# A change to a kernel

A Trainium2 kernel in raw Bass. Each change is traced through the code before it is run; then its result is given, and at the end why.

## The inputs

From the reference program:

~~~python
kernel_name = 'mk_xattn_ffn_d2_seqx_r8_8dd846'
~~~

The reference program's inputs, by name, type and shape:

~~~text
x: float32 [8, 128, 128]
ctx_1024: float32 [8, 77, 128]
L0_ffn_q_w: float32 [128, 128]
L0_ffn_q_b: float32 [128]
L0_ffn_k_w: float32 [128, 64]
L0_ffn_k_b: float32 [64]
L0_ffn_v_w: float32 [128, 64]
L0_ffn_v_b: float32 [64]
L0_ffn_o_w: float32 [128, 128]
L0_ffn_o_b: float32 [128]
L0_ffn_router_w: float32 [128, 8]
L0_ffn_router_b: float32 [8]
L0_ffn_w1: float32 [8, 128, 256]
L0_ffn_b1: float32 [8, 256]
L0_ffn_w2: float32 [8, 256, 128]
L0_ffn_b2: float32 [8, 128]
L1_xattn_w_sim: float32 [384]
L1_xattn_b_sim: float32 [1]
L1_xattn_W_qv: float32 [512, 128]
L1_xattn_b_qv: float32 [128]
L1_ffn_Wr: float32 [8, 128]
L1_ffn_W1: float32 [8, 128, 512]
L1_ffn_b1: float32 [8, 512]
L1_ffn_W2: float32 [8, 512, 128]
L1_ffn_b2: float32 [8, 128]
~~~

## The kernel

This version passes the check below. Parts that the changes do not touch are left out, as marked.

~~~python
import concourse.bass as bass
from concourse import mybir
from contextlib import ExitStack
FP32 = mybir.dt.float32
FP32R = mybir.dt.float32r
BF16 = mybir.dt.bfloat16
U32 = mybir.dt.uint32
ALU = mybir.AluOpType
ACT = mybir.ActivationFunctionType
AX = mybir.AxisListType
P = 128
D = 128
S = 128
# ... lines 14 to 32 left out
GROUPS = 4
# ... lines 34 to 36 left out
FRONT = ((0, 2), (2, 2), (4, 4))
BANK_A, BANK_B = (5, 2, 6), (7, 3, 4)
NFRONT = len(FRONT)
# ... lines 40 to 42 left out
MROWS = P
STACKED = 2
PAIR_OF_ONES = 1.0 + 0x3F80 / 2 ** 23
def build(nc, x, ctx_in, q_w, q_b, k_w, k_b, v_w, v_b, o_w, o_b, router_w, router_b, w1, b1, w2, b2,
          w_sim, b_sim, w_qv, b_qv, wr, fw1, fb1, fw2, fb2, out):
    stack = ExitStack()
    with stack:
# ... lines 50 to 102 left out
        DIAG = MROWS + MUSED
        spare = xn[2][:, :, :].rearrange("p b d -> p (b d)")
        msp = spare.bitcast(BF16)[:, 0:2 * LANES * DIAG].rearrange("p (a c) -> p a c", a=2)
        mT = sb("mT", [MROWS, 2, LANES, S], BF16)
        pair1 = sb("pair1", [P, 1])
        selg = sb("selg", [MROWS, GROUPS, S], BF16)
        selg_m = spare[:, LANES * DIAG:LANES * DIAG + MROWS].rearrange("p (g c) -> p g c", g=GROUPS)
        selg_c = sb("selg_c", [MROWS, GROUPS])
# ... lines 111 to 119 left out
        rbo = sb("rbo", [P, E0])
        b1o = sb("b1o", [P, E0, F0])
        iota = sb("iota", [P, E0])
        lg = sb("lg", [P, BATCH, E0])
        ex = sb("ex", [P, BATCH, E0])
        pb = sb("pb", [P, BATCH, E0])
        lg7 = sb("lg7", [P, BATCH, E1])
        power = sb("power", [P, BATCH])
        eps = sb("eps", [P, 1])
        nil = sb("nil", [P, 1])
        t1 = sb("t1", [P, BATCH])
        t2 = sb("t2", [P, BATCH])
        t3 = sb("t3", [P, BATCH])
        top = sb("top", [P, BATCH, 8])
        topi = sb("topi", [P, BATCH, 8], U32)
        topf = sb("topf", [P, BATCH, 2])
        eq = sb("eq", [P, 2, BATCH, E0])
        comb = sb("comb", [P, BATCH, E0])
        combT = sb("combT", [E0, NHALF, T])
        w1s = sb("w1s", [P, E0, F0 * P + F0])
        w1_hi = sb("w1_hi", [D, E0, F0 * P], FP32R)
        w1_lo = sb("w1_lo", [D, E0, F0 * P], FP32R)
        w2s = sb("w2s", [P, E0 * F0, D])
        b2s = sb("b2s", [E0, D])
        wqv = sb("wqv", [D, 4, D])
        bqv = sb("bqv", [P, D])
        bsim = sb("bsim", [P, 1])
        flat = lambda v: v[:, :, :].rearrange("p h t -> p (h t)")
        x3T, x4T, x4_hi, x4_lo, prT = (flat(v) for v in (xT[2], xT[3], ao_hi, ao2, pT[1]))
        hqT, hhT = flat(qk), flat(res1)
        nbm = sb("nbm", [HALF, len(UNITS)])
        bex = sb("bex", [HALF, len(UNITS), S])
        bsum = sb("bsum", [HALF, len(UNITS)])
        brec = sb("brec", [HALF, len(UNITS)])
        batt = sb("batt", [HALF, len(UNITS), S])
        battc = sb("battc", [P, BATCH])
        hcbar = sb("hcbar", [D, BATCH])
        w14 = xn[1]
        x2b = xn[0]
        wrn = sb("wrn", [E1, D])
        wrT = sb("wrT", [D, E1])
        f1s = sb("f1s", [D, F1 * P])
        f1_hi = sb("f1_hi", [D, F1 * P], FP32R)
        f1_lo = sb("f1_lo", [D, F1 * P], FP32R)
        f2s = sb("f2s", [P, F1, D])
        fb2s = sb("fb2s", [P, D])
        ex7 = sb("ex7", [P, BATCH, E1])
        s7 = sb("s7", [P, BATCH])
        n7 = sb("n7", [P, BATCH])
        p7 = sb("p7", [P, BATCH])
        x3b = xn[2]
        ident = sb("ident", [P, P])
        identb = sb("identb", [P, P], BF16)
        selden = sb("selden", [P, P])
        ones = sb("ones", [P, P])
        NROW = E0 * F0 + F1 + 3 + 1 + 1
        R_FB1, R_SIM, R_OB, R_QK = E0 * F0, E0 * F0 + F1, E0 * F0 + F1 + 3, E0 * F0 + F1 + 4
        rows = sb("rows", [NROW, P])
        cols = sb("cols", [P, NROW])
        ps = stack.enter_context(nc.psum_tensor("ps", [P, 8, 512], FP32))
        scratch_q = nc.dram_tensor("scratch_q", (LAT, TERMS, BATCH * S), BF16, kind="Internal").ap()
        scratch_k = nc.dram_tensor("scratch_k", (LAT, TERMS, BATCH * S), BF16, kind="Internal").ap()
        names = """x_in0 x_in1 x_in2 ctx_in0 ctx_in1 ctx_in2 small_in wr_in qkw_in vw_in w1_in w2_in qv_in f_in
            ident_ok identb_ok selden_ok zero_q zero_q1 zero_k zero_v1 ones_v ones_ok wqk_ok
            cols_ps cols_ok wr_ps wr_ok ctxw_ok w2sq_ok w1_split f1_split woT_ps woT_ok obs_ok rwo_ps rwo_ok w1o_ps w1o_ok b1o_ok
            ln0_var ln1_var ln2_var ln3_var ln0_rstd ln1_rstd ln2_rstd ln3_rstd
# ... lines 186 to 192 stand in the diff
            mxT_ps nbm_ok eps_ok power_ok bex_ok batt_ok bT_ps bT_ok hb_ps hb_ok w14_ok x2b_ok qv_ps x3_ok
            x4hi_ok x4lo_ok l7_ps l7_sub ex7_ok p7_ok x3b_ok f1_ps g_ok f2_ps y_ok stored
            dve_step act_step pool_step""".split()
        s = {n: sem(n) for n in names}
        def counter(eng, steps):
            done = [0]
            def did(ins):
                ins.then_inc(steps, 1)
                done[0] += 1
                return done[0]
            def after(n):
                eng.wait_ge(steps, n)
            return did, after
        def halves(h):
            return slice(h * HALF, (h + 1) * HALF)
        def fseqs(u):
            return slice(FRONT[u][0], sum(FRONT[u]))
        def ftoks(u, i=None):
            a, n = FRONT[u]
            return slice(a * S, (a + n) * S) if i is None else slice((a + i) * S, (a + i + 1) * S)
        def front_of(b):
            return next(u for u in range(NFRONT) if b < sum(FRONT[u]))
        def seqs(u):
            return slice(UNITS[u][0], sum(UNITS[u]))
        def toks(u, i=None):
            a, n = UNITS[u]
            return slice(a * S, (a + n) * S) if i is None else slice((a + i) * S, (a + i + 1) * S)
        def through(u, each=1):
            return sum(UNITS[u]) * each
        bank_a, bank_b = (6, 4, 0), (7, 5, 1)
        def sums(k):
            return sum(UNITS[j // E0][1] for j in range(k))
        def wide(t):
            return lambda n: t.unsqueeze(2).to_broadcast([t.shape[0], t.shape[1], n])
        def h1_bank(k, c):
            if k % 2 == 0 or k >= 2 * E0:
                return c
            return (6 if k < E0 else 4) + c
        block = stack.enter_context(nc.Block())
        def stages_of(text):
            found = [w.partition(":") for w in text.split()]
            return [(name, tuple(int(a) for a in args.split(",")) if args else ()) for name, _, args in found]
        plan = stages_of("""
            z_sel:0 z_sel:1 z_wqk z_q:0 z_identb z_mask z_msp z_v:0 z_selg z_den z_q:1 z_v:1 z_v:2 a_q:0 a_q:1 a_q:2 a_q:3 a_v:0 a_v:1 a_k z_const
            warm:20 p1_stats:0 p1_ctx:0 p1_stats:1 p1_norm:0 p1_T:0 warm:4 p1_ctx:1 p1_norm:1 p1_scores:0 p1_T:1 warm:2
            p1_soft:0 p1_pT:0 p1_scores:1 p1_stats:2 p1_av:0 p1_soft:1 p1_ln:0 p1_pT:1 p1_norm:2 p1_norm1:0 setup
            p1_av:1 p1_T2:0 p1_ctx:2 p1_ln:1 p1_qk:0 p1_split:0 p1_T:2 p1_norm1:1 p1_T2:1 p1_v:0
            rows:0 rows:1 p1_qk:1 selg rows:2 rows:3 z_spare
        """)
        LEAD = 6
# ... lines 243 to 254 stand in the diff
            ('den', (2,)): "fold:4 fold:5 w1:3 w1:4",
            ('den', (3,)): "fold:6 fold:7 w1:5",
            ('av', (5, 1)): "w1:6 w1:7 fw1 fb",
            ('s2', (4, 2)): "ctxw:0",
            ('av', (4, 1)): "ctxw:1",
            ('s2', (5, 1)): "ao2:0",
            ('av', (5, 2)): "router:0",
            ('av', (6, 1)): "combine:0",
            ('s2', (7, 0)): "p4_ctx:0",
            ('s2', (7, 2)): "p4_ctx:1",
            ('s2', (7, 3)): "cT:0",
            ('un', (7,)): "m1:0,0,0",
            ('den', (7,)): "m1:0,0,1 b2:0",
        }
        attention = []
        for n in range(-LEAD, steps + 3):
            b, g = n // GROUPS, n % GROUPS
            ahead_b, ahead_g = (n + LEAD) // GROUPS, (n + LEAD) % GROUPS
            if n + LEAD < steps:
                attention.append(("s1", (ahead_b, ahead_g)))
                if ahead_g == GROUPS - 1:
                    attention.append(("msp", (ahead_b,)))
                if ahead_b == 0 and ahead_g == GROUPS - 1:
                    attention.append(("mT", (0,)))
            if 0 <= n < steps:
                attention.append(("s2", (b, g)))
            if n % 2 == 0 and 2 <= n <= steps:
                attention += [("av", (m // GROUPS, m % GROUPS)) for m in (n - 2, n - 1)]
            if g == 0 and b > 0:
                attention.append(("un", (b - 1,)))
            if g == 2 and 0 <= b < BATCH - 1:
                attention += [("mT", (b + 1,)), ("mrow", (b + 1,))]
            if g == 2 and b > 0:
                attention += [("den", (b - 1,)), ("norm", (b - 1,))]
        for stage in attention:
            plan += [stage] + stages_of(meanwhile.get(stage, ""))
        plan += stages_of("""
            m1:0,1,0 gelu:0,0 x2_init:0 acc:0,0 ao2:1 m1:0,1,1 gelu:0,1 m2:0,0 router:1 m1:0,2,0 gelu:0,2
            m1:0,2,1 gelu:0,3 m1:0,3,0 acc:0,1 acc:0,2 m1:0,3,1 m2:0,1 m1:0,4,0 m2:0,2 m1:0,4,1 m2:0,3 gelu:0,4
            combine:1 acc:0,3 m1:0,5,0 m2:0,4 acc:0,4 acc:0,5 m1:0,5,1 m1:0,6,0 x2_init:1 m1:0,6,1 gelu:0,5 cT:1
            m1:0,7,0 m2:0,5 b2:1 m2:0,6 x2b:0 gelu:0,6 m1:0,7,1 acc:0,6 m1:1,0,0 acc:0,7 m1:1,0,1 acc:1,0 gelu:0,7
            gelu:1,0 m1:1,1,0 gelu:1,1 m1:1,1,1 m2:0,7 m2:1,0 gelu:1,2 gelu:1,3 p4_ln:0 acc:1,1 m1:1,2,0 m1:1,2,1
            m1:1,3,0 gelu:1,4 gelu:1,5 m2:1,1 p4_norm:0 m1:1,3,1 m1:1,4,0 m1:1,4,1 m2:1,2 acc:1,2 m1:1,5,0 m2:1,3
            m1:1,5,1 acc:1,3 gelu:1,6 p4_T:0 m2:1,4 acc:1,4 m1:1,6,0 m1:1,6,1 acc:1,5 m1:1,7,0 m2:1,5 m1:1,7,1
            p4_simd:0 m1:2,0,0 m2:1,6 gelu:1,7 p4_sim:0 m1:2,0,1 acc:1,6 m2:1,7 p4_nbm:0 m1:2,1,0 p4_mx:0
            p4_probs:0 gelu:2,0 acc:1,7 m2:2,0 p4_ln:1 p4_exp:0 gelu:2,1 m1:2,1,1 p4_pT:0 m1:2,2,0 m2:2,1 gelu:2,2
            acc:2,0 p4_norm:1 m1:2,2,1 p4_hq:0 gelu:2,3 acc:2,1 p4_hh:0 m1:2,3,0 p4_T:1 gelu:2,4 x2b:1 m1:2,3,1
            m2:2,2 acc:2,2 m1:2,4,0 m1:2,4,1 p4_outd:0 p4_out:0 m1:2,5,0 m2:2,3 m1:2,5,1 acc:2,3 m2:2,4 m1:2,6,0
            gelu:2,5 p5_ln:0 m1:2,6,1 p4_simd:1 gelu:2,6 p4_sim:1 m2:2,5 p4_exp:1 gelu:2,7 m1:2,7,0 p4_mx:1 acc:2,4
            p4_nbm:1 p5_norm:0 p4_probs:1 acc:2,5 acc:2,6 m2:2,6 m1:2,7,1 p5_T:0 p4_pT:1 m2:2,7 acc:2,7 p5_router:0
            p4_ln:2 x2b:2 p4_hh:1 p4_norm:2 p4_hq:1 p5_f1:0,0 p5_f1:0,1 p5_f1:0,2 p4_T:2 p5_exp:0 p4_outd:1
            p4_out:1 p4_sim:2 p4_simd:2 p5_f1:0,3 p5_f2:0,0 p4_exp:2 p5_ln:1 p4_mx:2 p5_f2:0,1 p5_prob:0 p5_T:1
            p5_f2:0,2 p4_pT:2 p5_norm:1 p4_nbm:2 p4_probs:2 p5_router:1 p4_hh:2 p4_hq:2 p5_end:0 p5_exp:1 p5_f2:0,3
            p5_f1:1,0 p4_out:2 p5_f1:1,1 p5_f1:1,2 p5_f1:1,3 p5_T:2 p4_outd:2 p5_ln:2 p5_norm:2 p5_f2:1,0
            p5_router:2 p5_prob:1 p5_f2:1,1 p5_prob:2 p5_exp:2 p5_f1:2,0 p5_end:1 p5_end:2 p5_f1:2,1 p5_f1:2,2
            p5_f1:2,3 p5_f2:2,0 p5_f2:2,1
        """)
        def run(stages):
            for name, args in plan:
                if name in stages:
                    stages[name](*args)
        @block.sync
        def _(sp):
            xv = x.rearrange("b t d -> t b d")
            cv = ctx_in.rearrange("b t d -> t b d")
            for u in range(NFRONT):
                sp.dma_start(x0[:, fseqs(u), :], xv[:, fseqs(u), :]).then_inc(s[f"x_in{u}"], 16)
                sp.dma_start(ctxn[:, fseqs(u), :], cv[:, fseqs(u), :]).then_inc(s[f"ctx_in{u}"], 16)
            sp.dma_start(qw_full[:, :], q_w).then_inc(s["qkw_in"], 16)
            sp.dma_start(wqk[:, LAT:2 * LAT], k_w).then_inc(s["qkw_in"], 16)
            sp.dma_start(wv[:, :], v_w).then_inc(s["vw_in"], 16)
            sp.dma_start(vb[:, :], v_b.partition_broadcast(P)).then_inc(s["vw_in"], 16)
            small = [
                (rows[0:E0 * F0, :], b1.rearrange("e (c p) -> (e c) p", c=F0)),
                (rows[R_FB1:R_FB1 + F1, :], fb1[EID, :].rearrange("(c p) -> c p", c=F1)),
                (rows[R_SIM:R_SIM + 3, :], w_sim.rearrange("(c p) -> c p", c=3)),
                (rows[R_OB:R_OB + 1, :], o_b.rearrange("(a p) -> a p", a=1)),
                (rows[R_QK:R_QK + 1, 0:LAT].rearrange("a (h k) -> a h k", k=KPH),
                 q_b.rearrange("(a h d) -> a h d", a=1, d=HD)[:, :, 0:KPH]),
                (rows[R_QK:R_QK + 1, LAT:2 * LAT], k_b.rearrange("(a p) -> a p", a=1)),
            ]
            for dst, src in small:
                sp.dma_start(dst, src).then_inc(s["small_in"], 16)
            sp.dma_start(bsim[:, :], b_sim.partition_broadcast(P)).then_inc(s["wr_in"], 16)
            sp.dma_start(wrn[:, :], wr).then_inc(s["wr_in"], 16)
            sp.dma_start(wo[:, :], o_w[0:LAT, :]).then_inc(s["w1_in"], 16)
            sp.dma_start(w1s[:, :, 0:F0 * P], w1.rearrange("e p f -> p e f")).then_inc(s["w1_in"], 16)
            sp.dma_start(rw[:, :], router_w).then_inc(s["w1_in"], 16)
            sp.dma_start(rb[:, :], router_b.partition_broadcast(P)).then_inc(s["w1_in"], 16)
# ... lines 344 to 350 stand in the diff
                                 part[0:LAT, q:q + 1, c].to_broadcast([LAT, m, n])).then_inc(s[f"parts_out{u}"], 16)
# ... lines 352 to 357 stand in the diff
                    sp.wait_ge(s["zero_k"], 1)
                else:
                    sp.wait_ge(s["zero_q"], 3)
                    sp.wait_ge(s["qbd_ok"], GROUPS)
                d = slice(c.start - h * T, c.stop - h * T)
                for j in range(LANES):
                    rows_ = slice(ROWS * j, ROWS * j + USED)
                    sq = scratch_q[:, :, c].rearrange("(g j k) r n -> j (k r) g n", g=GROUPS, j=LANES)[j]
# ... lines 366 to 373 stand in the diff
                sp.dma_start(f2s[:, :, :], fw2[EID].rearrange("(c p) d -> p c d", c=F1)).then_inc(s["f_in"], 16)
                sp.dma_start(fb2s[:, :], fb2[EID].partition_broadcast(P)).then_inc(s["f_in"], 16)
            def max_rows(b):
                if b < STACKED:
                    return
                h, i = b // HALF, b % HALF
                sp.wait_ge(s["mT_ok"], b + 1)
                for q in range(PARTS):
                    sp.dma_start(qbd[h][USED + q:USED + q + 1, :, :, i * S:(i + 1) * S],
                                 mT[GROUPS * q:GROUPS * (q + 1), b % 2, :, :]).then_inc(s["mrow_in"], 16)
# ... lines 384 to 390 stand in the diff
            did, after = counter(pool, s["pool_step"])
            a = did(pool.memset(ident[:, :], 0.0))
            after(a)
            pool.affine_select(out=ident[:, :], in_=ident[:, :], compare_op=ALU.not_equal, fill=1.0, base=0,
                               pattern=[[-1, P]], channel_multiplier=1).then_inc(s["ident_ok"], 1)
            pool.memset(eps[:, :], LN_EPS).then_inc(s["eps_ok"], 1)
            def clear(flat):
                n, step = flat.shape[1], 1024
                for i in range(0, n, step):
                    last = pool.memset(flat[:, i:min(n, i + step)], 0)
                return last
            def sel_rows(tile, parts_terms, first):
                a = did(pool.memset(tile.rearrange("p q g c -> p (q g c)").bitcast(U32), 0))
                after(a)
                for q, terms in enumerate(parts_terms):
                    heads = tile[:, q, :, :].rearrange("p g (j c) -> p (g j) c", j=LANES)
                    for r in terms:
                        v = heads[:, :, r:USED:TERMS]
                        last = pool.affine_select(out=v, in_=v, compare_op=ALU.not_equal, fill=1.0, base=-first,
                                                  pattern=[[-KPH, HEADS], [-1, KPH]], channel_multiplier=1)
                last.then_inc(s["selqk_ok"], 1)
            def values(u):
                i, n = FRONT[u][0] % HALF, FRONT[u][1]
                v = vpad[u // 2][:, i:i + n]
                if u < NFRONT - 1:
                    a = did(clear(v.rearrange("p b g j c -> p (b g j c)").bitcast(U32)))
                    after(a)
                else:
                    pool.wait_ge(s["zero_v1"], 2)
                for g in range(GROUPS):
                    last = pool.memset(v[:, :, g, :, 16 + KPH * g:16 + KPH * (g + 1)], 1.0)
                last.then_inc(s["ones_v"], 1)
            def queries(h, a, n):
                for g in range(GROUPS):
                    last = pool.memset(qbd[h][:, g, :, a * S:(a + n) * S].bitcast(U32), 0)
                last.then_inc(s["zero_q"], 1)
            def spare_rows():
                pool.wait_ge(s["qbd_ok"], GROUPS)
                pool.memset(kst[0][0:ROWS, :, T // 2:T].bitcast(FP32), PAIR_OF_ONES).then_inc(s["zero_q"], 1)
            def select(i):
                if i == 0:
                    sel_rows(selk, [(0, 3, 5), (1, 4), (2,)], LAT)
                else:
                    sel_rows(selq, [(0, 1, 2), (3, 4), (5,)], 0)
            def pick_q():
                pool.wait_ge(s["qkw_in"], 32)
                pool.tensor_copy(wqk[:, 0:LAT].rearrange("p (h k) -> p h k", k=KPH),
                                 qw_full[:, :].rearrange("p (h d) -> p h d", d=HD)[:, :, 0:KPH]).then_inc(s["wqk_ok"], 1)
            def ident_b():
                a = did(pool.memset(identb[:, :], 0.0))
                after(a)
                pool.affine_select(out=identb[:, :], in_=identb[:, :], compare_op=ALU.not_equal, fill=1.0, base=0,
                                   pattern=[[-1, P]], channel_multiplier=1).then_inc(s["identb_ok"], 1)
            def group_mask():
                a = did(pool.memset(selg_m[:, :, :], 0.0))
                after(a)
                pool.affine_select(out=selg_m[:, :, :], in_=selg_m[:, :, :], compare_op=ALU.not_equal, fill=1.0, base=0,
                                   pattern=[[-1, GROUPS], [-GROUPS, MROWS // GROUPS]], channel_multiplier=1).then_inc(s["selm_ok"], 1)
            def maxima():
# ... lines 450 to 456 stand in the diff
                    after(a)
                    v = tile[:, :].rearrange("p (j x) -> p j x", j=LANES)
                    for lo in (0, 16):
                        last = pool.affine_select(out=v[:, :, lo:lo + 16], in_=v[:, :, lo:lo + 16], compare_op=ALU.not_equal,
                                                  fill=1.0, base=base, pattern=[[-ROWS, LANES], [-1, 16]], channel_multiplier=1)
                last.then_inc(s["selden_ok"], 1)
            def constants():
                pool.memset(power[:, :], -0.5).then_inc(s["power_ok"], 1)
                for e in range(E0):
                    last = pool.memset(iota[:, e:e + 1], float(e))
                last.then_inc(s["power_ok"], 1)
            def split_w1(e):
                w = w1s[:, e, 0:F0 * P]
                pool.wait_ge(s["w1o_ok"], e + 1)
                a = did(pool.tensor_copy(w1_hi[:, e, :], w))
                after(a)
                pool.tensor_tensor(out=w1_lo[:, e, :], in0=w, in1=w1_hi[:, e, :].bitcast(FP32),
                                   op=ALU.subtract).then_inc(s["w1_split"], 1)
            def split_f1():
                pool.wait_ge(s["f_in"], 48)
                a = did(pool.tensor_copy(f1_hi[:, :], f1s[:, :]))
                after(a)
                pool.tensor_tensor(out=f1_lo[:, :], in0=f1s[:, :], in1=f1_hi[:, :].bitcast(FP32),
                                   op=ALU.subtract).then_inc(s["f1_split"], 1)
            def split_max(b):
                pool.wait_ge(s["s1_max"], GROUPS * (b + 1))
                pool.wait_ge(s["msp_zero"], 1)
                if b >= 2:
                    pool.wait_ge(s["mT_ps"], b - 1)
                v = nmax[:, b].rearrange("p g j -> p j g")
                r1 = nres1[:, b].rearrange("p g j -> p j g")
                m = msp[:, b % 2, :].rearrange("p (j c) -> p j c", j=LANES)[:, :, 0:MUSED].rearrange("p j (q g) -> p j q g", g=GROUPS)
                a = did(pool.tensor_copy(m[:, :, 0, :], v))
                after(a)
                a = did(pool.tensor_tensor(out=r1, in0=v, in1=m[:, :, 0, :], op=ALU.subtract))
                after(a)
                a = did(pool.tensor_copy(m[:, :, 1, :], r1))
                after(a)
                pool.tensor_tensor(out=m[:, :, 2, :], in0=r1, in1=m[:, :, 1, :], op=ALU.subtract).then_inc(s["msp_ok"], 1)
            def x2_bias(u):
                pool.wait_ge(s["moe_acc"], sums(E0 * (u + 1)))
                pool.wait_ge(s["qv_in"], 32)
                pool.tensor_tensor(out=x2b[:, seqs(u), :], in0=x2[:, seqs(u), :],
                                   in1=bqv[:, :].unsqueeze(1).to_broadcast([P, UNITS[u][1], D]), op=ALU.add).then_inc(s["x2b_ok"], 1)
            def rstd_of(i, u):
                pool.wait_ge(s[f"ln{i}_var"], u + 1)
                pool.wait_ge(s["power_ok"], 1)
                pool.tensor_tensor(out=rstd[:, i, seqs(u)], in0=veps[:, i, seqs(u)], in1=power[:, seqs(u)],
                                   op=ALU.pow).then_inc(s[f"ln{i}_rstd"], 1)
            run({"z_spare": spare_rows, "z_sel": select, "z_wqk": pick_q, "z_q": lambda u: queries(0, FRONT[u][0], FRONT[u][1]), "z_identb": ident_b,
                 "z_mask": group_mask, "z_msp": maxima, "z_v": values,
                 "z_selg": group_rows, "z_den": denominators, "z_const": constants, "msp": split_max, "w1": split_w1, "fw1": split_f1,
                 "p4_ln": lambda u: rstd_of(2, u), "x2b": x2_bias, "p5_ln": lambda u: rstd_of(3, u)})
        @block.scalar
        def _(act):
            did, after = counter(act, s["act_step"])
            act.preload_act_table_set("natural_log_exp_and_others")
            def rstd_of(i, u):
                act.wait_ge(s[f"ln{i}_var"], u + 1)
                act.wait_ge(s["eps_ok"], 1)
                a = did(act.activation(lnv[:, i, fseqs(u)], mv[:, i, fseqs(u), 1], ACT.Ln, bias=eps[:, 0:1]))
                after(a)
                act.activation(rstd[:, i, fseqs(u)], lnv[:, i, fseqs(u)], ACT.Exp, scale=-0.5).then_inc(s[f"ln{i}_rstd"], 1)
            def xT_of(i, u):
                act.wait_ge(s[f"xT{i}_ps"], u + 1)
                act.activation(flat(xT[i])[:, ftoks(u)], ps[:, BANK_A[u], 0:FRONT[u][1] * S], ACT.Copy).then_inc(s[f"xT{i}_ok"], 1)
            def fill(flat, word):
                act.wait_ge(s["ones_ok"], 3)
                return act.activation(flat, word[:, :].to_broadcast([P, flat.shape[1]]), ACT.Copy)
# ... lines 526 to 539 left out
            def ctx_T(u):
                n = FRONT[u][1]
# ... lines 542 to 544 left out
            def soft0(u):
                a, n = FRONT[u]
# ... lines 547 to 551 left out
            def pT0(u):
                act.wait_ge(s["pT0_ps"], u + 1)
                act.activation(flat(pT[0])[:, ftoks(u)], ps[0:CTX, BANK_A[u], 0:FRONT[u][1] * S], ACT.Copy).then_inc(s["pT0_ok"], 1)
            def qk_part0(u):
                act.wait_ge(s["qk_ps"], u + 1)
                act.wait_ge(s["cols_ok"], 1)
                act.activation(part[:, 0, ftoks(u)], ps[:, BANK_B[u], 0:FRONT[u][1] * S], ACT.Identity,
# ... lines 559 to 562 left out
            def maxT(b):
                act.wait_ge(s["mT_ps"], b + 1)
                if b >= 2:
                    if b - 2 < STACKED:
                        act.wait_ge(s["s2_ps"], GROUPS * (b - 1))
                    else:
                        act.wait_ge(s["mrow_in"], 16 * PARTS * (b - 1 - STACKED))
                r = MUSED if b >= STACKED else MROWS
                act.activation(mT[0:r, b % 2, :, :], ps[0:r, 7, :].rearrange("p (j q) -> p j q", j=LANES), ACT.Copy).then_inc(s["mT_ok"], 1)
            def soft(b, g):
                n = b * GROUPS + g
                act.wait_ge(s["s2_ps"], n + 1)
                if n >= 3:
                    act.wait_ge(s["av_ps"], n - 2)
                act.activation(pexp[:, n % 3, :], ps[:, 2 + n % 2, :], ACT.Exp, scale=KPH ** -0.5).then_inc(s["p_ok"], 1)
            def unnorm(b):
                act.wait_ge(s["av_ps"], GROUPS * (b + 1))
                if b >= 2:
                    act.wait_ge(s["ao_ok"], b - 1)
                act.activation(un[:, b % 2, :], ps[:, 5 + b % 2, 0:S], ACT.Copy).then_inc(s["un_ok"], 1)
            def inverse(b):
                act.wait_ge(s["den_ps"], b + 1)
                if b >= 2:
                    act.wait_ge(s["ao_ok"], b - 1)
                act.activation(rden[:, b % 2, :], ps[:, 4, 0:S], ACT.Ln).then_inc(s["ln_ok"], 1)
                act.wait_ge(s["ln_ok"], b + 1)
                act.activation(rden[:, b % 2, :], rden[:, b % 2, :], ACT.Exp, scale=-1.0).then_inc(s["rden_ok"], 1)
            def high_part(h):
                act.wait_ge(s["ao_ok"], HALF * (h + 1))
# ... lines 592 to 656 left out
            run({"a_q": queries, "a_v": values, "a_k": keys, "setup": setup, "p1_stats": lambda u: rstd_of(0, u), "p1_ctx": ctx_T, "p1_T": lambda u: xT_of(0, u),
                 "p1_soft": soft0, "p1_pT": pT0, "p1_ln": lambda u: rstd_of(1, u), "p1_T2": lambda u: xT_of(1, u),
                 "p1_qk": qk_part0, "p4_ctx": sim0, "mT": maxT, "s2": soft, "un": unnorm, "den": inverse, "oT": wo_T, "fold": fold, "ao2": high_part, "router": router,
# ... lines 660 to 662 left out
        def _(dve):
# ... lines 664 to 681 left out
            def norm_of(i, src, group, u):
                dve.wait_ge(s[f"ln{i}_rstd"], u + 1)
                for b in range(group.start, group.stop):
                    dve.scalar_tensor_tensor(out=xn[i][:, b, :], in0=src[:, b, :], scalar=mv[:, i, b, 0:1],
                                             in1=rstd[:, i, b:b + 1].to_broadcast([P, D]), op0=ALU.subtract,
                                             op1=ALU.mult).then_inc(s[f"ln{i}_norm"], 1)
            def sel_groups():
                dve.wait_ge(s["selm_ok"], 1)
                dve.tensor_reduce(selg_c[:, :], selg_m[:, :, :], axis=AX.X, op=ALU.add).then_inc(s["selc_ok"], 1)
# ... lines 691 to 693 left out
            def ctx_w(h):
                dve.wait_ge(s["ctxT_ok"], NFRONT)
# ... lines 696 to 701 left out
            def scores0(u):
                us, n = fseqs(u), FRONT[u][1]
# ... lines 704 to 706 left out
            def soft0(u):
                us = fseqs(u)
                dve.wait_ge(s["pr0_ok"], sum(FRONT[u]))
                dve.reciprocal(rr[0][:, us], rs[0][:, us]).then_inc(s["rr0_ok"], 1)
            def av0(u):
                a, n = FRONT[u]
# ... lines 713 to 718 left out
            def ln1(u):
                dve.wait_ge(s["x1_ok"], sum(FRONT[u]))
                var_of(1, x1, fseqs(u))
            def split(u):
                c = ftoks(u)
                dve.wait_ge(s["part0_ok"], u + 1)
                for dst in (flat(res1)[:, c], part[:, 1, c]):
                    a = did(dve.scalar_tensor_tensor(out=dst, in0=ps[:, BANK_B[u], 0:FRONT[u][1] * S], scalar=cols[:, R_QK:R_QK + 1],
# ... lines 727 to 730 left out
            def add_v(u):
                a, n = FRONT[u]
# ... lines 733 to 741 left out
            def rows_of(g):
                dve.wait_ge(s["kq_ok"], g + 1)
                dve.wait_ge(s["zero_q"], 1)
                for j in range(LANES):
                    r = slice(ROWS * j, ROWS * (j + 1))
                    last = dve.tensor_copy(qbd[0][r, g, j, 0:FRONT[0][1] * S], kst[0][r, g, T // 2:T])
                last.then_inc(s["qbd_ok"], 1)
            def s1(b, g):
                n = b * GROUPS + g
                dve.wait_ge(s["s1_ps"], n + 1)
                dve.tensor_reduce(nmax[:, b, g, :], ps[:, n % 2, :].rearrange("p (j t) -> p j t", t=S), axis=AX.X,
                                  op=ALU.max, negate=True).then_inc(s["s1_max"], 1)
            def norm(b):
                h, i = b // HALF, b % HALF
                dve.wait_ge(s["rden_ok"], b + 1)
                dve.tensor_tensor(out=aoT[:, h, i * S:(i + 1) * S], in0=ps[:, 4, S:2 * S], in1=rden[:, b % 2, :],
                                  op=ALU.mult).then_inc(s["ao_ok"], 1)
# ... lines 759 to 779 left out
            def logits(hs, bank, h, bias, psum_ready, sub_done, neg, lg):
# ... lines 781 to 785 left out
                else:
                    a = did(dve.tensor_tensor(out=pb[:, hs, :], in0=v, in1=bias[:, :].unsqueeze(1).to_broadcast([P, HALF, E0]), op=ALU.add))
# ... lines 788 to 794 left out
            def combine(h):
# ... lines 796 to 817 left out
                for k in range(2):
                    a = did(dve.tensor_tensor(out=eq[:, k, hs, :], in0=iota[:, :].unsqueeze(1).to_broadcast([P, HALF, E0]),
# ... lines 820 to 829 left out
            def x2_start(h):
                hs = halves(h)
                dve.wait_ge(s["av_ps"], GROUPS * BATCH)
# ... lines 833 to 924 left out
            run({"p1_stats": stats0, "ctxw": ctx_w, "p1_scores": scores0, "p1_soft": soft0, "p1_av": av0, "p1_ln": ln1,
                 "p1_norm": lambda u: norm_of(0, x0, fseqs(u), u), "p1_norm1": lambda u: norm_of(1, x1, fseqs(u), u),
                 "p1_split": split, "p1_v": add_v, "selg": sel_groups, "s1": s1, "norm": norm, "oT": wo_T, "fr": router_fold, "fb": bias_fold, "ao2": low_part, "router": router, "combine": combine, "x2_init": x2_start, "rows": rows_of,
                 "acc": acc, "p4_ln": ln2, "p4_norm": lambda u: norm_of(2, x2, seqs(u), u), "p4_simd": sim, "p4_nbm": nbmax,
                 "p4_probs": probs1, "p4_hh": products, "p4_outd": p4_out, "p5_ln": ln3,
                 "p5_norm": lambda u: norm_of(3, x3, seqs(u), u), "p5_router": router1, "p5_prob": prob7, "p5_end": last_add})
        @block.tensor
        def _(pe):
# ... lines 933 to 946 left out
            def to_T(i, u):
                a, n = FRONT[u]
# ... lines 949 to 953 left out
            def ctx_T(u):
                a, n = FRONT[u]
# ... lines 956 to 960 left out
            def scores0(u):
                a, n = FRONT[u]
                pe.wait_ge(s["xT0_ok"], u + 1)
                pe.wait_ge(s["ctxT_ok"], u + 1)
                for m in range(n):
                    last = mm(ps[:, BANK_B[u], m * CTX:(m + 1) * CTX], flat(xT[0])[:, ftoks(u, m)], ctxT[:, a + m, :])
                last.then_inc(s["sc0_ps"], 1)
            def pT0(u):
                a, n = FRONT[u]
                for m in range(n):
                    pe.wait_ge(s["pr0_ok"], a + m + 1)
                    last = nc.tensor.transpose(ps[0:CTX, BANK_A[u], m * S:(m + 1) * S], pr[0][:, a + m, :], ident[:, :])
                last.then_inc(s["pT0_ps"], 1)
            def av0(u):
                a, n = FRONT[u]
                pe.wait_ge(s["pr0_ok"], a + n)
                pe.wait_ge(s["pT0_ok"], u + 1)
                for m in range(n):
                    last = mm(ps[:, BANK_B[u], m * D:(m + 1) * D], flat(pT[0])[:, ftoks(u, m)], ctxn[:, a + m, :])
                last.then_inc(s["av0_ps"], 1)
            def qkv(u):
                a, n = FRONT[u]
                pe.wait_ge(s["xT1_ok"], u + 1)
                pe.wait_ge(s["wqk_ok"], 1)
                pe.wait_ge(s["x1_ok"], a + n)
                mm(ps[:, BANK_B[u], 0:n * S], wqk[:, :], flat(xT[1])[:, ftoks(u)]).then_inc(s["qk_ps"], 1)
                pe.wait_ge(s["vw_in"], 32)
                for m in range(n):
                    last = mm(ps[:, BANK_A[u], m * LAT:(m + 1) * LAT], flat(xT[1])[:, ftoks(u, m)], wv[:, :])
                last.then_inc(s["v_ps"], 1)
            def cols_of(b):
                return slice((b % HALF) * S, (b % HALF + 1) * S)
            def rows_of(g):
                pe.wait_ge(s["part_ok"], 1)
                pe.wait_ge(s["selqk_ok"], 2)
                if g == 0:
                    pe.wait_ge(s["wr_ok"], 1)
                elif g == GROUPS - 1:
                    pe.wait_ge(s["v_ok"], 1)
                n = FRONT[0][1] * S
                for sel, lo in ((selk, 0), (selq, n)):
                    for q in range(PARTS):
                        last = mm(ps[:, ROW_BANKS[g], lo:lo + n], sel[:, q, g, :], part[:, q, 0:n], q == 0, q == PARTS - 1)
                last.then_inc(s["rows_ps"], 1)
            def s1(b, g):
                n, h, u = b * GROUPS + g, b // HALF, front_of(b)
                if u:
                    pe.wait_ge(s[f"stack_in{u}"], 16 * 2 * LANES)
                else:
                    pe.wait_ge(s["kq_ok"], g + 1)
                    pe.wait_ge(s["qbd_ok"], g + 1)
                if n >= 2:
                    pe.wait_ge(s["s1_max"], n - 1)
                for j in range(LANES):
                    last = mm(ps[:, n % 2, j * S:(j + 1) * S], qbd[h][:, g, j, cols_of(b)], kst[h][:, g, cols_of(b)])
                last.then_inc(s["s1_ps"], 1)
            def maxT(b):
                pe.wait_ge(s["msp_ok"], b + 1)
                pe.wait_ge(s["identb_ok"], 1)
                pe.wait_ge(s["mT_ok"] if b else s["kq_ok"], b or GROUPS)
                for j in range(LANES):
                    dst = ps[:, 7, j * S:(j + 1) * S]
                    if b >= STACKED:
                        last = mm(dst[0:MUSED], msp[:, b % 2, DIAG * j:DIAG * j + MUSED], identb[:, :])
                    else:
                        last = mm(dst, msp[:, b % 2, MROWS * j:MROWS * (j + 1)], identb[:, :])
                last.then_inc(s["mT_ps"], 1)
            def s2(b, g):
                n, h = b * GROUPS + g, b // HALF
                if b >= STACKED:
# ... lines 1031 to 1037 stand in the diff
                    pe.wait_ge(s["v_ok"] if n == 0 else s["part_ok"], 2)
                dst = ps[:, 2 + n % 2, :].rearrange("p (j q) -> p j q", j=LANES)
                keys, queries = kst[h][:, g, cols_of(b)], qbd[h][:, g, :, cols_of(b)]
                if b >= STACKED:
                    mm(dst, keys, queries).then_inc(s["s2_ps"], 1)
                else:
                    mm(dst, keys, queries, True, False)
                    mm(dst, selg[:, g, :], mT[:, b % 2, :, :], False, True).then_inc(s["s2_ps"], 1)
            def av(b, g):
                n, h = b * GROUPS + g, b // HALF
                pe.wait_ge(s["p_ok"], n + 1)
                pe.wait_ge(s["v_ok"], front_of(b) + 1)
                if g == 0 and b >= 2:
                    pe.wait_ge(s["un_ok"], b - 1)
                elif g == 0:
                    pe.wait_ge(s["v_ok"] if b else s["kq_ok"], NFRONT if b else GROUPS)
                for j in range(LANES):
                    last = mm(ps[ROWS * j:ROWS * (j + 1), 5 + b % 2, 0:S], vpad[h][:, b % HALF, g, j, :],
                              pexp[:, n % 3, j * S:(j + 1) * S], start=g == 0, stop=g == GROUPS - 1)
                last.then_inc(s["av_ps"], 1)
            def den(b):
                pe.wait_ge(s["un_ok"], b + 1)
                pe.wait_ge(s["selden_ok"], 1)
                pe.wait_ge(s["ao_ok"] if b else s["rwo_ok"], b or 1)
                if 1 <= b <= HALF:
                    pe.wait_ge(s["w1o_ok"], 2 * b)
                elif b > HALF:
                    pe.wait_ge(s["lg_sub"], 1)
                mm(ps[:, 4, 0:S], selden[:, :], un[:, b % 2, :])
                mm(ps[:, 4, S:2 * S], selnum[:, :], un[:, b % 2, :]).then_inc(s["den_ps"], 1)
            def wo_T():
                pe.wait_ge(s["w1_in"], 64)
                pe.wait_ge(s["part_ok"], NFRONT)
                nc.tensor.transpose(ps[:, 4, 0:LAT], wo[:, :], ident[0:LAT, 0:LAT]).then_inc(s["woT_ps"], 1)
            def router_fold():
                pe.wait_ge(s["woT_ok"], 1)
                pe.wait_ge(s["obs_ok"], 1)
                mm(ps[:, 4, 0:E0], woT[:, :, :, :, :].rearrange("p j a g v -> p (j a g v)"), rw[:, :])
                mm(ps[:, 4, E0:2 * E0], obs[:, :], rw[:, :]).then_inc(s["rwo_ps"], 1)
            def fold(e):
                if e % 2:
                    pe.wait_ge(s["w1o_ok"], e)
                else:
                    pe.wait_ge(s["ao_ok"], e // 2 + 1)
                n = F0 * P
                mm(ps[:, 4, 0:n], woT[:, :, :, :, :].rearrange("p j a g v -> p (j a g v)"), w1s[:, e, 0:n])
                for c in range(F0):
                    last = mm(ps[:, 4, n + c:n + c + 1], w1s[:, e, c * P:(c + 1) * P], cols[:, R_OB:R_OB + 1])
                last.then_inc(s["w1o_ps"], 1)
            def router(h):
                pe.wait_ge(s["ao_ok"], BATCH if h else HALF + 1)
                for n in range(HALF):
                    last = mm(ps[:, 4, n * E0:(n + 1) * E0], aoT[:, h, n * S:(n + 1) * S], rwo[:, :])
                last.then_inc(s["lg_ps"], 1)
            def comb_T(h):
                pe.wait_ge(s["comb_ok"], h + 1)
                if h:
                    pe.wait_ge(s["lg_sub"], NHALF)
                else:
                    pe.wait_ge(s["mT_ok"], BATCH)
                for n in range(HALF):
                    last = nc.tensor.transpose(ps[0:E0, (7, 4)[h], n * S:(n + 1) * S], comb[:, h * HALF + n, :], ident[:, :])
                last.then_inc(s["cT_ps"], 1)
            def bias2(h):
                pe.wait_ge(s["cT_ok"], h + 1)
                pe.wait_ge(s["w2_in"], 32)
                pe.wait_ge(s["x2_init"] if h else s["un_ok"], h or BATCH - 1)
# ... lines 1105 to 1111 left out
            def m1(u, e, c):
# ... lines 1113 to 1117 left out
                elif k == 1:
                    pe.wait_ge(s["un_ok"], BATCH)
# ... lines 1120 to 1129 left out
            def m2(u, e):
                k = u * E0 + e
                pe.wait_ge(s["gelu_ok"], F0 * (k + 1))
                if k < 2:
                    pe.wait_ge(s["p_ok"], GROUPS * BATCH)
# ... lines 1135 to 1141 left out
            def sim0(h):
                pe.wait_ge(s["w2sq_ok"], 1)
                pe.wait_ge(s["ctxT_ok"], NFRONT)
                pe.wait_ge(s["s1_max"], GROUPS * BATCH)
# ... lines 1146 to 1221 left out
            run({"warm": warm, "setup": setup, "p1_ctx": ctx_T, "p1_T": lambda u: to_T(0, u), "p1_scores": scores0, "p1_pT": pT0, "p1_av": av0,
                 "p1_T2": lambda u: to_T(1, u), "p1_qk": qkv, "s1": s1, "mT": maxT, "s2": s2, "av": av,
# ... lines 1224 to 1249 left out
~~~

## The check

Each version is built for the chip and then run in the instruction-level simulator with its race detector on. The run must end, and the outputs must be finite and agree with the reference within bounds. A version can fail by a data race, a semaphore race, a deadlock, NaN or inf, wrong values, a read of memory that it has not written, or a refusal by the build. The simulator fills memory that was never written with NaN and refuses most reads of bytes that still belong to an earlier tile.

## Change 1, to the kernel above

~~~diff
--- before.py
+++ after.py
@@ -186,7 +186,7 @@
             ln0_norm ln1_norm ln2_norm ln3_norm xT0_ps xT1_ps xT2_ps xT3_ps xT0_ok xT1_ok xT2_ok xT3_ok
             ctxT_ps ctxT_ok sc0_ps sc0_max pr0_ok rr0_ok pT0_ps pT0_ok av0_ps x1_ok
             qk_ps part0_ok v_ps v_ok part_ok parts_out1 parts_out2 stack_in1 stack_in2 selqk_ok rows_ps kq_ok qbd_ok
-            s1_ps s1_max mrow_in msp_zero msp_ok selm_ok selc_ok selg_ok mT_ps mT_ok s2_ps p_ok av_ps un_ok den_ps ln_ok rden_ok ao_ok
+            s1_ps s1_max mrow_in msp_zero msp_ok selm_ok selc_ok mT_ps mT_ok s2_ps p_ok av_ps un_ok den_ps ln_ok rden_ok ao_ok
             aohi_ok ao2_ok lg_ps lg_sub ex_ok comb_ok cT_ps cT_ok b2_ps x2_init
             h1_ps gelu_ok h2_ps moe_acc
             sr_ps sr_ok sim_ps sc1_ok sim_sub pr1_ok pn1_ok pT1_ps pT1_ok hq_ps hq_ok hh_ok
@@ -243,12 +243,12 @@
         steps = BATCH * GROUPS
         meanwhile = {
             ('s1', (0, 1)): "p1_split:1 p1_scores:2",
-            ('s1', (0, 3)): "p1_parts:1 p1_soft:2 p1_pT:2",
+            ('s1', (0, 3)): "p1_parts:1 stacks:1 p1_soft:2 p1_pT:2",
             ('s1', (1, 0)): "p1_v:1 p1_av:2",
             ('s2', (0, 0)): "p1_ln:2",
             ('s2', (0, 1)): "p1_norm1:2 p1_T2:2",
             ('s2', (0, 2)): "p1_qk:2 p1_split:2",
-            ('s2', (0, 3)): "p1_parts:2 p1_v:2",
+            ('s2', (0, 3)): "p1_parts:2 stacks:2 late p1_v:2",
             ('s2', (1, 1)): "oT fr",
             ('den', (0,)): "fold:0 fold:1 w1:0",
             ('den', (1,)): "fold:2 fold:3 w1:1 w1:2",
@@ -344,7 +344,7 @@
             sp.dma_start(w2s[:, :, :], w2.rearrange("e (c p) d -> p (e c) d", c=F0)).then_inc(s["w2_in"], 16)
             sp.dma_start(b2s[:, :], b2).then_inc(s["w2_in"], 16)
             def parts(u):
-                h, c, n = u // 2, ftoks(u), FRONT[u][1] * S
+                c, n = ftoks(u), FRONT[u][1] * S
                 sp.wait_ge(s["part_ok"], u + 1)
                 for q, r, m in Q_RUNS:
                     sp.dma_start(scratch_q[:, r:r + m, c],
@@ -352,6 +352,8 @@
                 for q, r, m in K_RUNS:
                     sp.dma_start(scratch_k[:, r:r + m, c],
                                  part[LAT:2 * LAT, q:q + m, c]).then_inc(s[f"parts_out{u}"], 16)
+            def stacks(u):
+                h, c = u // 2, ftoks(u)
                 sp.wait_ge(s[f"parts_out{u}"], 16 * (len(Q_RUNS) + len(K_RUNS)))
                 if h:
                     sp.wait_ge(s["zero_q1"], GROUPS)
@@ -366,8 +368,7 @@
                     sk = scratch_k[:, :, c].rearrange("(g j k) r n -> j (k r) g n", g=GROUPS, j=LANES)[j]
                     sp.dma_start(kst[h][rows_, :, d], sk).then_inc(s[f"stack_in{u}"], 16)
                     sp.dma_start(qbd[h][rows_, :, j, d], sq).then_inc(s[f"stack_in{u}"], 16)
-                if u < NFRONT - 1:
-                    return
+            def late_weights():
                 sp.dma_start(wqv[:, :, :], w_qv.rearrange("(k p) d -> p k d", k=4)).then_inc(s["qv_in"], 16)
                 sp.dma_start(bqv[:, :], b_qv.partition_broadcast(P)).then_inc(s["qv_in"], 16)
                 sp.dma_start(f1s[:, :], fw1[EID]).then_inc(s["f_in"], 16)
@@ -384,7 +385,7 @@
             def store(u):
                 sp.wait_ge(s["y_ok"], through(u))
                 sp.dma_start(out.rearrange("b t d -> t b d")[:, seqs(u), :], y[:, seqs(u), :]).then_inc(s["stored"], 16)
-            run({"p1_parts": parts, "mrow": max_rows, "p5_end": store})
+            run({"p1_parts": parts, "stacks": stacks, "late": late_weights, "mrow": max_rows, "p5_end": store})
             sp.wait_ge(s["stored"], 16 * len(UNITS))
         @block.gpsimd
         def _(pool):
@@ -450,7 +451,7 @@
                 pool.memset(msp[:, :, :], 0.0).then_inc(s["msp_zero"], 1)
             def group_rows():
                 pool.wait_ge(s["selc_ok"], 1)
-                pool.tensor_copy(selg[:, :, :], selg_c[:, :].unsqueeze(2).to_broadcast([MROWS, GROUPS, S])).then_inc(s["selg_ok"], 1)
+                pool.tensor_copy(selg[:, :, :], selg_c[:, :].unsqueeze(2).to_broadcast([MROWS, GROUPS, S])).then_inc(s["selm_ok"], 1)
             def denominators():
                 for tile, base in ((selden, -16), (selnum, 0)):
                     a = did(pool.memset(tile[:, :], 0.0))
@@ -1031,7 +1032,7 @@
                     pe.wait_ge(s["mrow_in"], 16 * PARTS * (b + 1 - STACKED))
                 else:
                     pe.wait_ge(s["mT_ok"], b + 1)
-                    pe.wait_ge(s["selg_ok"], 1)
+                    pe.wait_ge(s["selm_ok"], 2)
                 if n >= 2:
                     pe.wait_ge(s["p_ok"], n - 1)
                 else:
~~~

### Trace

**Step 1. Hunks in order.**
- Names list: `selg_ok` is removed, so one semaphore fewer is allocated. `selm_ok` and `selc_ok` stay.
- `meanwhile`: `('s1', (0, 3))` gains `stacks:1` directly after `p1_parts:1`. `('s2', (0, 3))` gains `stacks:2 late` directly after `p1_parts:2`.
- `parts(u)`: `h` leaves its first line. `c, n = ftoks(u), FRONT[u][1] * S` stay.
- New function `stacks(u)` with `h, c = u // 2, ftoks(u)`. It takes the `parts_out{u}` wait, the zero waits and the loads into `kst` and `qbd`.
- `if u < NFRONT - 1: return` goes. `late_weights()` takes the `wqv`, `bqv`, `f1s`, `f2s` and `fb2s` loads.
- The SP `run` dictionary gains `"stacks"` and `"late"`.
- Pool `group_rows` increments `selm_ok` where it incremented `selg_ok`.
- PE `s2`, for `b < STACKED`, waits for `selm_ok` at 2 where it waited for `selg_ok` at 1.

**Step 2. Does the parser accept the new stage words?**
`stages_of` partitions each word at ":". `stacks:1` becomes `("stacks", (1,))`, and `late` has empty args and becomes `("late", ())`. `run` calls `stages[name](*args)`, giving `stacks(1)` and `late_weights()`, which fit both signatures. Among the printed dictionaries only SP's has these keys, so the other engines skip the words. Part of the ACT and PE dictionaries is left out.

**Step 3. Are all locals defined after the split?**
In `parts`, the DMAs use `q, r, m, c, n` (`to_broadcast([LAT, m, n])`), and `h` appears in none of the printed lines. In `stacks`, the body uses `h` in `if h:`, in `d = slice(c.start - h * T, c.stop - h * T)` and in `kst[h]` and `qbd[h]`, and it uses `c` in the two scratch slices. The only `n` there is inside rearrange strings. Both sets of locals are complete.

**Step 4. What does the SP queue look like, before and after?**
The plan names `p1_parts` only with 1 and 2.
- Before, u=1: scratch writes, `parts_out1` wait, zero waits, stack loads, return. After: `parts(1)` emits the writes and `stacks(1)` emits the rest. The next words, `p1_soft:2` and `p1_pT:2`, are not SP stages.
- Before, u=2: the same sequence followed by the weight loads. After: `parts(2)`, `stacks(2)`, `late_weights()`, all adjacent in one string.

Could an `mrow` stage slip between them? `("mrow", (b+1,))` is a separate entry in `attention`, and the `meanwhile` words follow their own stage as one block. Nothing enters between them. `mrow` for b=1 returns at `if b < STACKED`. The first one that issues is b=2, appended at n=6, after `s2` (0,3) at n=3. The emitted SP stream is therefore identical in order.

**Step 5. Is the DRAM write followed by the DRAM read still guarded?**
The Trainium skill's DMA page says that two DMAs on one queue are not ordered and that the reader must wait for the full completion count. `stacks(u)` opens with `sp.wait_ge(s[f"parts_out{u}"], 16 * (len(Q_RUNS) + len(K_RUNS)))`. Each of the `Q_RUNS` and `K_RUNS` DMAs adds 16 to `parts_out{u}`. The full total is required and the semaphore is separate per u, so that wait closes the hazard.

**Step 6. Are the guards on `qbd` and `kst` intact?**
For u=1, h=0, so SP takes `zero_q` at 3 and `qbd_ok` at GROUPS=4. The increments of `zero_q` are `z_q:0`, `z_q:1` and `z_spare`, which make 3. `spare_rows` itself waits for `qbd_ok` at 4. For u=2, h=1, so SP takes `zero_q1` at 4 and `zero_k` at 1. `stack_in{u}` receives two DMAs per lane, and PE waits for `16 * 2 * LANES`. None of these counts moved.

**Step 7. Do the late loads still occur exactly once?**
`late` appears once. `split_f1` waits for `f_in` at 48: `f1s`, `f2s` and `fb2s` give 3·16=48. `x2_bias` waits for `qv_in` at 32: `wqv` and `bqv` give 32. Both totals are reached once and are never exceeded.

**Step 8. Can the second `selm_ok` increment satisfy the DVE's wait?**
The chain in order:
- Pool `group_mask`: the affine_select on `selg_m` raises `selm_ok` to 1.
- DVE `sel_groups`: `dve.wait_ge(s["selm_ok"], 1)`, then the reduce raises `selc_ok` to 1.
- Pool `group_rows`: `pool.wait_ge(s["selc_ok"], 1)`, then the copy raises `selm_ok` to 2.

The copy cannot start until the DVE reduce has completed, and the reduce starts only after the DVE wait has passed. So at the DVE wait only the mask's increment can exist. The second increment is ordered behind that wait by `selc_ok`, not merely by Pool's queue, so no different increment can meet it.

**Step 9. Can PE pass at 2 with the copy unfinished?**
The printed increments of `selm_ok` are exactly two, each executed once, as `z_mask` and `z_selg` each occur once. Reaching 2 needs both. The increment is attached to the `tensor_copy`, and the Trainium skill's GPSIMD page says that an instruction completes when all eight cores have finished and the writes have landed. All of `selg` is therefore present when PE reads `selg[:, g, :]`. The wait sits in every `s2` with b of 0 or 1. The value stays at 2, so later trips such as (1,3) pass too.

**Step 10. Does sharing the semaphore create a cycle?**
PE at `s2` (0,0) needs Pool's `z_selg`, which needs the DVE's `selg`, which needs `z_mask`. This is the same dependency set as with `selg_ok`. In the plan `z_mask` precedes `z_selg` on Pool, and DVE `selg` comes after `rows:1`. `rows_of` needs `zero_q` at 1, which `z_q:0` supplies before Pool blocks in `z_selg`. No new edge appears.

**Step 11. Could a stale name remain?**
Both printed uses of `selg_ok` are converted, the increment and the wait. Some lines are left out, including parts of DVE and PE functions. A hidden use would raise a key error at build, but no printed line suggests one. `counter` and the other names do not depend on position in the list.

**Step 12. Weighing.**
The SP change only divides a function and keeps its emission order. The semaphore change reuses `selm_ok` for a second stage in a strictly serial handshake. The riskiest access is PE's read of `selg` under the shared semaphore. It is closed by `pe.wait_ge(s["selm_ok"], 2)` together with `pool.wait_ge(s["selc_ok"], 1)` ahead of the second increment. The forecast is that this version passes.

Verdict before the run: it passes the check (chance of passing: 96 in 100).

### Result

The version passed the check.

## Why change 1 passed

A near version failed with a data race:

~~~text
RaceCondition: Single-core race (core 0)
WRITE(kst0) without proper synchronization with prior op WRITE(kst0) that updates stack_in1 to 16, but this WRITE only waited on stack_in1 >= 0. Both are SDMA packets (numbered per (queue, engine) ring, over the whole run, in the order their producers registered them): prior is packets on HWDGE queue of SP (qSPDynamicHW) engines 0,1,2,3,4,5,6,7,8,9,10,11 (#30 on engine 0); current is packets on HWDGE queue of SP (qSPDynamicHW) engines 0,1,2,3,4,5,6,7,8,9,10,11 (#38 on engine 0): same ring (engine 0), but no packet from #30 up to (not including) #38 carries DMB or WB, and a bit on the later pac [cut]
[cut]
~~~

From that version to this one:

~~~diff
--- before.py
+++ after.py
@@ -187,5 +187,5 @@
             ctxT_ps ctxT_ok sc0_ps sc0_max pr0_ok rr0_ok pT0_ps pT0_ok av0_ps x1_ok
             qk_ps part0_ok v_ps v_ok part_ok parts_out1 parts_out2 stack_in1 stack_in2 selqk_ok rows_ps kq_ok qbd_ok
-            s1_ps s1_max mrow_in msp_zero msp_ok selm_ok selc_ok selg_ok mT_ps mT_ok s2_ps p_ok av_ps un_ok den_ps ln_ok rden_ok ao_ok
+            s1_ps s1_max mrow_in msp_zero msp_ok selm_ok selc_ok mT_ps mT_ok s2_ps p_ok av_ps un_ok den_ps ln_ok rden_ok ao_ok
             aohi_ok ao2_ok lg_ps lg_sub ex_ok comb_ok cT_ps cT_ok b2_ps x2_init
             h1_ps gelu_ok h2_ps moe_acc
@@ -244,10 +244,10 @@
         meanwhile = {
             ('s1', (0, 1)): "p1_split:1 p1_scores:2",
-            ('s1', (0, 3)): "p1_parts:1 stacks:1 stacks:1 p1_soft:2 p1_pT:2",
+            ('s1', (0, 3)): "p1_parts:1 stacks:1 p1_soft:2 p1_pT:2",
             ('s1', (1, 0)): "p1_v:1 p1_av:2",
             ('s2', (0, 0)): "p1_ln:2",
             ('s2', (0, 1)): "p1_norm1:2 p1_T2:2",
             ('s2', (0, 2)): "p1_qk:2 p1_split:2",
-            ('s2', (0, 3)): "p1_parts:2 stacks:2 late stacks:2 late p1_v:2",
+            ('s2', (0, 3)): "p1_parts:2 stacks:2 late p1_v:2",
             ('s2', (1, 1)): "oT fr",
             ('den', (0,)): "fold:0 fold:1 w1:0",
@@ -452,5 +452,5 @@
             def group_rows():
                 pool.wait_ge(s["selc_ok"], 1)
-                pool.tensor_copy(selg[:, :, :], selg_c[:, :].unsqueeze(2).to_broadcast([MROWS, GROUPS, S])).then_inc(s["selg_ok"], 1)
+                pool.tensor_copy(selg[:, :, :], selg_c[:, :].unsqueeze(2).to_broadcast([MROWS, GROUPS, S])).then_inc(s["selm_ok"], 1)
             def denominators():
                 for tile, base in ((selden, -16), (selnum, 0)):
@@ -1033,5 +1033,5 @@
                 else:
                     pe.wait_ge(s["mT_ok"], b + 1)
-                    pe.wait_ge(s["selg_ok"], 1)
+                    pe.wait_ge(s["selm_ok"], 2)
                 if n >= 2:
                     pe.wait_ge(s["p_ok"], n - 1)
~~~

The place most easily broken is the SP stream. `stacks` writes `kst[h]` and `qbd[h]` with one increment of 16 per DMA on `stack_in{u}`, and no wait stands between those DMAs. That is sound only if each slice is written once. The passing strings `"p1_parts:1 stacks:1 p1_soft:2 p1_pT:2"` and `"p1_parts:2 stacks:2 late p1_v:2"` call each once, and the lanes use disjoint `rows_`.

The near version has `stacks:1 stacks:1`. The second call's waits on `parts_out1`, `zero_q` and `qbd_ok` are already met, so it writes the same `kst[0]` rows again. The message names this: WRITE(kst0) against a prior WRITE(kst0) on the same ring, with `stack_in1 >= 0`. The DMA page also says that sharing a queue does not order two DMAs; only the full completion count does. Doubling would also let increments of both calls fill PE's `16 * 2 * LANES`.

The original wait order survives the split: `sp.wait_ge(s[f"parts_out{u}"], ...)` opens `stacks`.

The shared `selm_ok` is sound from the code. DVE waits for 1, and its reduce raises `selc_ok`. Only after that does Pool's copy raise `selm_ok` to 2, which PE awaits. The near version still used `selg_ok`, so its run says nothing about this part.

On a chip. No chip run of this version is shown, and a pass in the simulator leaves that open.

The trace in hindsight. The forecast was right. Steps 4, 5 and 8 decided it: the SP stream is unchanged, the full `parts_out{u}` count guards the scratch reads, and `selc_ok` orders the second `selm_ok` increment behind DVE's wait. Step 6 names the waits on `zero_q1` and `zero_k` but not their increments, which stand in left-out lines; those waits did not change. Steps 2 and 11 left open whether an unprinted dictionary or an unprinted use of `selg_ok` would break; the passing build and run settle that. Step 7 counted `late` once; step 4 covered the single call of each `stacks` without saying what a second call would do.

To carry over. When a DMA routine is split into separately scheduled stages, count how often each new stage name occurs in the plan and confirm that its opening wait moved with it. When two stages share one semaphore, check that no different increment can meet a wait for the lower value; here the later one is ordered behind that wait.
